# A change to a kernel

A Trainium2 kernel in raw Bass. Each change is traced through the code before it is run; then its result is given, and at the end why.

## The inputs

From the reference program:

~~~python
kernel_name = 'mk_flamingo_gated_d2_seqx_r4_4ac92a'
~~~

The reference program's inputs, by name, type and shape:

~~~text
x: float32 [8, 256, 256]
ctx_1024: float32 [8, 120, 256]
mask_Bx1xS2_bk0: bool [8, 1, 120]
mask_SxS2_fk0: float32 [256, 120]
mask_BxS2_bf0: bool [8, 120]
g_xattn: float32 [2]
g_ffn: float32 [2]
L0_xattn_Wq: float32 [256, 256]
L0_xattn_bq: float32 [256]
L0_xattn_Wk: float32 [256, 256]
L0_xattn_bk: float32 [256]
L0_xattn_Wv: float32 [256, 256]
L0_xattn_bv: float32 [256]
L0_xattn_Wo: float32 [256, 256]
L0_xattn_bo: float32 [256]
L0_ffn_Wq: float32 [16, 64, 256]
L0_ffn_Wk: float32 [16, 64, 256]
L0_ffn_Wv: float32 [8, 64, 256]
L0_ffn_Ws: float32 [16, 8, 256]
L0_ffn_Wd: float32 [16, 8, 256]
L0_ffn_Wo: float32 [8, 256, 64]
L1_xattn_W_q: float32 [256, 256]
L1_xattn_b_q: float32 [256]
L1_xattn_W_k: float32 [256, 256]
L1_xattn_b_k: float32 [256]
L1_xattn_W_v: float32 [256, 256]
L1_xattn_b_v: float32 [256]
L1_xattn_W_o: float32 [256, 256]
L1_xattn_b_o: float32 [256]
L1_ffn_Wg: float32 [256, 12]
L1_ffn_Wup: float32 [12, 256, 1024]
L1_ffn_bup: float32 [12, 1024]
L1_ffn_Wdown: float32 [12, 1024, 256]
L1_ffn_bdown: float32 [12, 256]
~~~

## The kernel

This version passes the check below. Parts that the changes do not touch are left out, as marked.

~~~python
from contextlib import ExitStack
import numpy as np
import concourse.bass as bass
from concourse import mybir
from concourse.alu_op_type import AluOpType as ALU
ACT = mybir.ActivationFunctionType
AX_X = mybir.AxisListType.X
F32 = mybir.dt.float32
F16 = mybir.dt.float16
BF16 = mybir.dt.bfloat16
I32 = mybir.dt.int32
U8 = mybir.dt.uint8
P = 128
# ... lines 14 to 21 left out
B, SQ, D = 8, 256, 256
# ... lines 23 to 28 left out
TILES = B * SQ // P
TPB = SQ // P
# ... lines 31 to 47 left out
    last = None
# ... lines 49 to 51 left out
        last = pe.matmul(out, lhs[1], rhs[0], start=False, stop=(n == len(terms) - 1))
# ... lines 53 to 76 left out
SETUP_BANKS = 4
STRAIGHT_AFTER = 11
def setup_stage(nc, a, s):
    with ExitStack() as ctx:
# ... lines 81 to 92 left out
        ps = ctx.enter_context(nc.psum_tensor("setup_psum", [P, SETUP_BANKS + 1, 512], F32))
# ... lines 94 to 130 left out
        def _(act):
# ... lines 132 to 140 left out
            for g, (_, dst, _) in enumerate(groups):
                act.wait_ge(transposed, g + 1)
                act.activation(flat(dst[0]), ps[:, g % SETUP_BANKS, :], ACT.Copy, scale=SPLIT).then_inc(hi_made, 1)
# ... lines 144 to 152 left out
        def _(pool):
# ... lines 154 to 174 left out
            pool.dma_start(s.bdown[:], a["L1_ffn_bdown"]).then_inc(small_loaded, 16)
            pool.dma_start(s.causal[:], a["mask_SxS2_fk0"].rearrange("(t p) k -> p t k", p=P)).then_inc(small_loaded, 16)
        @block.tensor
        def _(pe):
            pe.wait_ge(ident_made, 1)
            for g, (src, _, load) in enumerate(groups):
# ... lines 181 to 183 left out
                for j in range(4):
                    last = pe.transpose(ps[:, g % SETUP_BANKS, j * P:(j + 1) * P], src[j], s.ident[:])
                last.then_inc(transposed, 1)
            pe.wait_ge(small_loaded, 16 * SMALL_LOADS)
            pe.transpose(ps[:, SETUP_BANKS, 0:8], rows[:], s.ident[0:8, 0:8])
            pe.transpose(ps[:, SETUP_BANKS, 8:8 + E1 * 8], rowsu[:], s.ident[0:E1 * 8, 0:E1 * 8]).then_inc(transposed, 1)
        @block.vector
        def _(dve):
# ... lines 192 to 194 left out
            for g, (_, dst, _) in enumerate(groups):
# ... lines 196 to 200 left out
                dve.scalar_tensor_tensor(flat(dst[1]), ps[:, g % SETUP_BANKS, :], SPLIT, flat(dst[0]),
# ... lines 202 to 210 left out
            for w, scale in enumerate((1.0, DK ** -0.5)):
                dve.tensor_scalar(both(s.bqk[:])[:, :, w], both(ps[:, SETUP_BANKS, 0:8])[:, :, w], scale, None, ALU.mult)
            dve.tensor_reduce(s.odd_of[:], s.head_of[:].rearrange("p (j i) -> p i j", i=2), AX_X, ALU.add)
            dve.tensor_copy(s.bup[:], ps[:, SETUP_BANKS, 8:8 + E1 * 8].rearrange("p (e m) -> p e m", e=E1))
# ... lines 215 to 262 left out
def xattn_stage(nc, a, s, layer):
    t = f"x{layer}_"
    w = (s.w0, s.w1)[layer]
    with ExitStack() as ctx:
# ... lines 267 to 290 left out
        ps = ctx.enter_context(nc.psum_tensor(t + "ps", [P, 8, 512], F32))
        front, back = ps[:, 0, :], ps[:, 1, :]
        S = lambda u: ps[:, 2 + u % 2, 0:HG * SK].rearrange("p (h k) -> p h k", h=HG)
        PT = lambda u: ps[0:SK, 4 + u % 2, :].rearrange("p (h q) -> p h q", h=HG)
        O = lambda ti: ps[:, 6 + ti, 0:H * (DK + 1)].rearrange("p (h d) -> p h d", h=H)
# ... lines 296 to 512 left out
        def _(dve):
# ... lines 514 to 535 left out
            def evacuate(b, j):
                par = b % 2
                if j in XA_ACT:
                    dve.wait_ge(act_front, len(XA_ACT) * b + XA_ACT.index(j) + 1)
# ... lines 540 to 661 left out
def ffn_stage(nc, a, s):
# ... lines 663 to 668 left out
    with ExitStack() as ctx:
# ... lines 670 to 702 left out
        ps = ctx.enter_context(nc.psum_tensor(t + "ps", [P, 8, 512], F32))
        bank = lambda use: ps[:, USE[use] % 2, :]
        S = lambda h: ps[:, 2 + h % 2, :].rearrange("p (t k) -> p t k", t=TPB)
        PT = lambda h: ps[:, 4 + h % 2, :]
        O = lambda h: ps[:, 6 + (h // 2) % 2, 0:4 * VW].rearrange("p (h t d) -> p h t d", h=2, t=TPB)
# ... lines 708 to 1065 left out
        def _(dve):
# ... lines 1067 to 1148 left out
            def reciprocals(b, hp):
                h = 2 * hp
                dve.wait_ge(pv_done, H * b + h + 2)
                r = rs[hp % 2][:].rearrange("p (h t) -> p h t", h=2)
                dve.reciprocal(r, O(h)[:, :, :, DH]).then_inc(rs_done, 1)
            def back_lo(b, ti):
                use = b, (F_Z, ti)
                dve.wait_ge(act_high, HIGH[use] + 1)
                dve.tensor_tensor(zt[:, 1].rearrange("p c q -> p (c q)"), bank(use),
                                  zt[:, 0].rearrange("p c q -> p (c q)"), ALU.subtract).then_inc(z_done, 1)
            def update(b, ti):
                use, tile = (b, (F_OUT, ti)), TPB * b + ti
                dve.wait_ge(front_ready, USE[use] + 1)
                dve.scalar_tensor_tensor(s.x[:, tile, :], bank(use)[:, 0:D], s.tgu[:, 2:3], s.x[:, tile, :],
                                         ALU.mult, ALU.add).then_inc(out_done, 1)
                dve.wait_ge(out_done, tile + 1)
                tile_stats(dve, chain, s, tile)
            normalised_x(0)
            dve.wait_ge(made, 6)
            chain(dve.tensor_copy(rank16[:], s.rank[:, E1 - E0:E1]))
            for j in range(FF_FRONT - 1):
                if j == 0:
                    low_x(0)
                low(0, j)
                if j == 1:
                    dve.wait_ge(act_high, HIGH[0, (F_GATES, 0)] + 1)
                if j in GATE_STEPS:
                    gate_choice(GATE_STEPS.index(j))
                if j + 1 in VALUE_STEPS:
                    spread_values(0, VALUE_STEPS.index(j + 1))
            for b in range(B + 1):
                for h in range(H):
                    if b < B:
                        maxima(b, h)
                    if h == 0 and b < B - 1:
                        normalised_x(b + 1)
                    earlier(b, h, FF_LAG - 1, pt_part)
                    if h % 2 == 1:
                        if h >= 5 and b < B:
                            reciprocals(b, (h - 5) // 2)
                        elif h < 5 and b >= 1:
                            reciprocals(b - 1, (h - 5) // 2 + H // 2)
                    if h == 0 and b < B:
                        low(b, FF_FRONT - 1)
                    if h >= 1 and b < B - 1:
                        if h == 1:
                            low_x(b + 1)
                        low(b + 1, h - 1)
                    if b >= 1:
                        for ti in range(TPB):
                            if h == HEADS_STEPS[ti]:
                                heads_lo(b - 1, ti)
                            if h == MASK_STEPS[ti]:
                                spread_masks(b - 1, ti)
                            if h == SPLIT_STEPS[ti]:
                                back_lo(b - 1, ti)
                            if h == UPDATE_STEPS[ti]:
                                update(b - 1, ti)
                    if b < B - 1:
                        if h == GATE_STEPS[0]:
                            dve.wait_ge(act_high, HIGH[b + 1, (F_GATES, 0)] + 1)
                        if h in GATE_STEPS:
                            gate_choice(GATE_STEPS.index(h))
                        if h in VALUE_STEPS:
                            spread_values(b + 1, VALUE_STEPS.index(h))
            rsqrt_all(dve, Chain(dve, s.stage_step, RSQRT_LINKS, 1), s)
GATE_STEPS = [2, 3, 4, 5, 6]
VALUE_STEPS = [10, 11, 12, 13]
HEADS_STEPS = [4, 4]
MASK_STEPS = [7, 8]
M = HID // P
BT = TPB * P
NB = (TOP1 * TILES * P + E1 * (BT - 1)) // BT
CHOICES = TOP1 * TILES
UP_PAIRS = M // 2
LAST_TURN = (NB - 4) // 2
TOKENS = TILES * P
META = 1 + E1
WIDE = 272
RING = 6
# ... lines 1229 to 1234 stand in the diff
              "table_written", "out_based")
EXPERT_SEMS = ("up_hi", "up_split", "down_hi", "down_split", "turned", "xt_split", "u_ready",
               "h_gelu", "h_hi", "h_done", "y_ready", "y_done")
LOAD_SEMS = (*(f"{n}{i}" for n in ("u_loaded", "d_loaded", "y_added") for i in range(2)),
             *(f"x_loaded{i}" for i in range(RING)))
def run_blocks(eng, slot):
    for j in range(3):
        slot(j, j % 2, j // 2)
    with eng.Fori(1, LAST_TURN) as i:
        slot(2 * i + 1, 1, i)
        slot(2 * i + 2, 0, i + 1)
    for j in range(2 * LAST_TURN + 1, NB):
        slot(j, j % 2, j // 2)
def moe_stage(nc, a, s, out):
    t = "m_"
    rows_in = s.rows_in
    with ExitStack() as ctx:
        sb = lambda name, shape, dt=F32: ctx.enter_context(nc.sbuf_tensor(t + name, shape, dt))
        sems = {name: ctx.enter_context(nc.semaphore(t + name))
                for name in (*ROUTE_SEMS, *EXPERT_SEMS, *LOAD_SEMS)}
        sem = lambda name: sems[name]
        row_of = sb("row_of", [P, COLUMNS], I32)
        expert_of = sb("expert_of", [1, NB], I32)
        with ExitStack() as work:
            buf = lambda name, shape, dt=F32: work.enter_context(nc.sbuf_tensor(t + name, shape, dt))
            two = lambda name, shape, dt=F32: [buf(f"{name}{i}", shape, dt) for i in range(2)]
            uraw, draw = two("uraw", [P, C, HID]), two("draw", [P, M, D])
            us, dsp = two("us", [P, 2, C, HID], F16), two("ds", [P, 2, M, D], F16)
            xg = [buf(f"xg{i}", [P, TPB, WIDE]) for i in range(RING)]
            xt = two("xt", [P, 2, C, BT], F16)
            ps = work.enter_context(nc.psum_tensor(t + "ps", [P, 8, 512], F32))
            bue = two("bue", [P, M])
            weights = ExpertWeights(a, s, sem, uraw, draw, us, dsp, bue, expert_of)
            ident16 = buf("ident16", [P, P], F16)
            route(nc, s, t, sem, ps, xt, xg, rows_in, row_of, expert_of, weights, ident16, out)
            run_experts(nc, s, t, sem, work, ps, xg, xt, rows_in, row_of, ident16, out, weights)
def gather_rows(pool, j, sem, xg, rows_in, row_of):
    for ti in range(TPB):
        column = j * TPB + ti
        pool.indirect_dma_start(xg[j % RING][:, ti, :], None, rows_in[:, :],
                                bass.IndirectOffsetOnAxis(row_of[:, column:column + 1], 0)).then_inc(sem(f"x_loaded{j % RING}"), 16)
class ExpertWeights:
    def __init__(self, a, s, sem, uraw, draw, us, dsp, bue, expert_of):
        self.a, self.s, self.expert_of = a, s, expert_of
        self.uraw, self.draw, self.us, self.dsp, self.bue = uraw, draw, us, dsp, bue
        self.u_loaded = [sem(f"u_loaded{i}") for i in range(2)]
        self.d_loaded = [sem(f"d_loaded{i}") for i in range(2)]
        self.up_hi, self.up_split = sem("up_hi"), sem("up_split")
        self.down_hi, self.down_split = sem("down_hi"), sem("down_split")
        self.u_ready, self.y_ready = sem("u_ready"), sem("y_ready")
    def load_up(self, sp, j, par, turn=0, first=False):
        e = sp.value_load(self.expert_of[0:1, bass.ds(j, 1)], min_val=0, max_val=E1 - 1)
        if not first:
            sp.wait_ge(self.up_split, j + 1)
        sp.dma_start(self.uraw[par][:],
                     self.a["L1_ffn_Wup"][bass.ds(e, 1)].rearrange("o (c p) h -> (o p) c h", p=P)).then_inc(self.u_loaded[par], 16)
    def load_down(self, sp, j, par, turn=0, first=False):
        e = sp.value_load(self.expert_of[0:1, bass.ds(j, 1)], min_val=0, max_val=E1 - 1)
        if not first:
            sp.wait_ge(self.down_split, j + 1)
        sp.dma_start(self.draw[par][:],
                     self.a["L1_ffn_Wdown"][bass.ds(e, 1)].rearrange("o (m p) d -> (o p) m d", p=P)).then_inc(self.d_loaded[par], 16)
    def split_up_hi(self, act, j, par, turn, first=False):
        act.wait_ge(self.u_loaded[par], 16 * (turn + 1))
        if not first:
            act.wait_ge(self.u_ready, UP_PAIRS * (j + 1))
        act.activation(self.us[par][:, 0], self.uraw[par][:], ACT.Copy, scale=SPLIT).then_inc(self.up_hi, 1)
    def split_down_hi(self, act, j, par, turn, first=False):
        act.wait_ge(self.d_loaded[par], 16 * (turn + 1))
        if not first:
            act.wait_ge(self.y_ready, TPB * (j + 1))
        act.activation(self.dsp[par][:, 0], self.draw[par][:], ACT.Copy, scale=SPLIT).then_inc(self.down_hi, 1)
    def split_up_lo(self, dve, j, par, turn=0):
        e = dve.value_load(self.expert_of[0:1, bass.ds(j, 1)], min_val=0, max_val=E1 - 1)
        dve.tensor_copy(self.bue[par][:].unsqueeze(1), self.s.bup[:, bass.ds(e, 1), :])
        dve.wait_ge(self.up_hi, j + 1)
        dve.scalar_tensor_tensor(self.us[par][:, 1], self.uraw[par][:], SPLIT, self.us[par][:, 0],
                                 ALU.mult, ALU.subtract).then_inc(self.up_split, 1)
    def split_down_lo(self, dve, j, par, turn=0):
        dve.wait_ge(self.down_hi, j + 1)
        dve.scalar_tensor_tensor(self.dsp[par][:, 1], self.draw[par][:], SPLIT, self.dsp[par][:, 0],
                                 ALU.mult, ALU.subtract).then_inc(self.down_split, 1)
def route(nc, s, t, sem, ps, xt, xg, rows_in, row_of, expert_of, weights, ident16, out):
    xn_ready, xn_hi, xn_split = sem("xn_ready"), sem("xn_hi"), sem("xn_split")
    tr_ready, tr_done = sem("tr_ready"), sem("tr_done")
    gate_done = sem("gate_done")
    cw_exp, cwt_ready, cwt_done, b_ready, b_done = (
        sem("cw_exp"), sem("cwt_ready"), sem("cwt_done"), sem("b_ready"), sem("b_done"))
    dve_step = sem("dve_step")
    cw_ready, shifted = sem("cw_ready"), sem("shifted")
    masks_made = sem("masks_made")
    sel_ready = sem("sel_ready")
    counted = sem("counted")
    experts_ready = sem("experts_ready")
    hot_ready, map_ready, map_done = sem("hot_ready"), sem("map_ready"), sem("map_done")
    table_written, out_based = sem("table_written"), sem("out_based")
    with ExitStack() as prep:
        sb = lambda name, shape, dt=F32: prep.enter_context(nc.sbuf_tensor(t + name, shape, dt))
        two = lambda name, shape, dt=F32: [sb(f"{name}{i}", shape, dt) for i in range(2)]
        xn = sb("xn", [P, TILES, WIDE])
        limbs = xn[:].bitcast(F16)[:, :, 0:2 * D].rearrange("p t (l d) -> p t l d", l=2)
        xf = [xg[AHEAD + i][:, :, 0:D] for i in range(2)]
        token = sb("token", [P, TILES], I32)
        g, work, hit = (sb(n, [P, TILES, E1]) for n in ("g", "work", "hit"))
        chosen = sb("chosen", [P, TOP1, TILES, E1])
        picked = sb("picked", [P, TOP1, TILES, E1])
        sel, cw = sb("sel", [P, TILES, E1]), sb("cw", [P, TILES, E1])
        cw_out = xn[:, :, D + 1:D + META]
        sel16 = sb("sel16", [P, TILES, E1], F16)
        before, ones = sb("before", [P, P], F16), sb("ones", [P, P], F16)
        place = sb("place", [P, TILES, E1])
        top = sb("top", [P, 3, TILES])
        filled, blocks, sums = sb("filled", [P, E1], I32), sb("blocks", [P, E1]), two("sums", [P, SHIFT + E1])
        ends, start = sums[1][:, SHIFT:SHIFT + E1], sb("start", [P, E1])
        slot_f, slot_i = sb("slot_f", [P, CHOICES]), sb("slot_i", [P, CHOICES], I32)
        lane_i, column_i = sb("lane_i", [P, CHOICES], I32), sb("column_i", [P, CHOICES], I32)
        lane_2, column_2 = (sb(n, [P, CHOICES, 2], F16) for n in ("lane_2", "column_2"))
        lanes_i, lanes = sb("lanes_i", [P, P], I32), sb("lanes", [P, P], F16)
        row_i, row_2 = sb("row_i", [P, TILES], I32), sb("row_2", [P, TILES, 2], F16)
        lane_hot = sb("lane_hot", [P, CHOICES, P], F16)
        column_hot = weights.dsp[1][:].rearrange("p l m d -> p (l m d)")[:, 0:CHOICES * COLUMNS].rearrange(
            "p (n k) -> p n k", n=CHOICES)
        nth, nth_f = sb("nth", [1, NB], I32), sb("nth_f", [1, NB])
        past, expert_f = sb("past", [1, NB, E1]), sb("expert_f", [1, NB])
        cwt = sb("cwt", [E1, TILES * P])
        tr = lambda k: ps[:, k % 2, :].bitcast(F16)
        G = ps[:, 2, 0:TILES * E1].rearrange("p (t e) -> p t e", t=TILES)
        RANK = ps[:, 3, 0:TILES * E1].rearrange("p (t e) -> p t e", t=TILES)
# ... lines 1363 to 1369 stand in the diff
            chain = Chain(pool, masks_made)
            chain(pool.tensor_copy(ident16[:], s.ident[:]))
            pool.memset(ones[:], 1.0)
            chain(pool.memset(before[:], 1.0))
            chain(pool.iota(row_i[:], [[P, TILES]], base=1, channel_multiplier=1))
            chain(pool.iota(lanes_i[:], [[1, P]], base=0, channel_multiplier=0))
            pool.tensor_copy(row_2[:], bcast(row_i[:], 2))
            chain(pool.tensor_copy(lanes[:], lanes_i[:]))
            pool.iota(nth[:], [[1, NB]], base=0, channel_multiplier=0)
            pool.memset(xn[:, :, D + META:WIDE], 0.0)
            for i in range(2):
                pool.memset(sums[i][:, 0:SHIFT], 0.0)
            pool.iota(token[:], [[P, TILES]], base=0, channel_multiplier=1)
            pool.affine_select(out=before[:], in_=before[:], compare_op=ALU.is_ge, fill=0.0, base=-1,
                               pattern=[[1, P]], channel_multiplier=-1).then_inc(masks_made, 1)
            pool.wait_ge(table_written, 16)
            pool.wait_ge(map_done, 1)
            for j in range(AHEAD):
                gather_rows(pool, j, sem, xg, rows_in, row_of)
        @block.sync
        def _(sp):
            sp.wait_ge(cw_ready, 1)
            sp.dma_start(rows_in[1:1 + TOKENS, :].rearrange("(t p) d -> p t d", p=P), xn[:]).then_inc(table_written, 16)
            sp.wait_ge(experts_ready, 1)
            for j in range(2):
                weights.load_up(sp, j, j, first=True)
            for j in range(2):
                weights.load_down(sp, j, j, first=True)
            sp.wait_ge(b_done, B)
            sp.dma_start(out.rearrange("b (t p) d -> p (b t) d", p=P), s.x[:]).then_inc(out_based, 16)
        @block.scalar
        def _(act):
            def high_part(k):
                act.wait_ge(xn_ready, k + 1)
                act.activation(limbs[:, TPB * k:TPB * k + TPB, 0, :], xf[k % 2], ACT.Copy, scale=SPLIT).then_inc(xn_hi, 1)
            high_part(0)
            for k in range(B):
                if k + 1 < B:
                    high_part(k + 1)
                act.wait_ge(tr_ready, k + 1)
                if k >= 2:
                    act.wait_ge(gate_done, k - 1)
                act.activation(xt[k % 2][:].rearrange("p l c q -> p (l c q)"), tr(k), ACT.Copy).then_inc(tr_done, 1)
            act.wait_ge(shifted, 1)
            act.activation(work[:], work[:], ACT.Exp).then_inc(cw_exp, 1)
            for q in range(TILES // 4):
                act.wait_ge(cwt_ready, q + 1)
                act.activation(cwt[:, q * 512:(q + 1) * 512], CW_T(q), ACT.Copy).then_inc(cwt_done, 1)
            weights.split_up_hi(act, 0, 0, 0, first=True)
            weights.split_up_hi(act, 1, 1, 0, first=True)
            weights.split_down_hi(act, 0, 0, 0, first=True)
        @block.tensor
        def _(pe):
            def gate(k):
                pe.wait_ge(tr_done, k + 1)
                for ti in range(TPB):
                    last = matmul3(pe, G[:, TPB * k + ti, :],
# ... lines 1427 to 1432 stand in the diff
                if k >= 2:
                    pe.wait_ge(tr_done, k - 1)
                for hl in range(2):
                    for c in range(C):
                        for ti in range(TPB):
                            at = (hl * C + c) * SQ + ti * P
                            last = pe.transpose(tr(k)[:, at:at + P], limbs[:, TPB * k + ti, hl, c * P:(c + 1) * P], ident16[:])
                last.then_inc(tr_ready, 1)
                if k >= 1:
                    gate(k - 1)
            gate(B - 1)
            pe.wait_ge(masks_made, 6)
            pe.wait_ge(sel_ready, 1)
            pe.matmul(RANK, before[:], sel16[:], start=True, stop=False)
            for tile in range(TILES - 1):
                pe.matmul(RANK[:, tile + 1:, :], ones[:], bcast_mid(sel16[:, tile, :], TILES - 1 - tile),
                          start=False, stop=(tile == TILES - 2))
            for tile in range(TILES):
                last = pe.matmul(TOTAL, ones[:], sel16[:, tile, :], start=(tile == 0), stop=(tile == TILES - 1))
            last.then_inc(counted, 1)
            pe.wait_ge(cw_ready, 1)
            for q in range(TILES // 4):
                if q >= 2:
                    pe.wait_ge(cwt_done, q - 1)
# ... lines 1457 to 1476 stand in the diff
            dve.scalar_tensor_tensor(limbs[:, tiles, 1, :], xf[k % 2], SPLIT, limbs[:, tiles, 0, :],
                                     ALU.mult, ALU.subtract).then_inc(xn_split, 1)
        @block.vector
        def _(dve):
            chain = Chain(dve, dve_step)
            dve.sem_inc(weights.up_split, 2)
            dve.sem_inc(weights.down_split, 2)
            for k in range(B):
                if k >= 2:
                    dve.wait_ge(xn_split, k - 1)
                for ti in range(TPB):
                    tile = TPB * k + ti
                    ins = dve.tensor_scalar(xf[k % 2][:, ti, :], s.x[:, tile, :], s.mv[:, tile, 0:1],
                                            s.rstd[:, tile:tile + 1], ALU.subtract, ALU.mult)
                ins.then_inc(xn_ready, 1)
                if k >= 1:
                    lo_part(dve, k - 1)
            lo_part(dve, B - 1)
            dve.wait_ge(gate_done, B)
            chain(dve.tensor_scalar(g[:], G, UNSPLIT, None, ALU.mult))
            src = g[:]
            for r in range(TOP1):
                most = top[:, min(r, 1), :]
                chain(dve.tensor_reduce(most, src, AX_X, ALU.max))
                chain(dve.tensor_tensor(hit[:], src, bcast(most, E1), ALU.is_equal))
                chain(dve.tensor_tensor(hit[:], hit[:], bcast_mid(s.rank[:], TILES), ALU.mult))
                chain(dve.tensor_reduce(top[:, 2, :], hit[:], AX_X, ALU.max))
                chain(dve.tensor_tensor(chosen[:, r], hit[:], bcast(top[:, 2, :], E1), ALU.is_equal))
                if r < TOP1 - 1:
                    chain(dve.scalar_tensor_tensor(work[:], chosen[:, r], MASKED, src, ALU.mult, ALU.add))
                    src = work[:]
            chain(dve.tensor_tensor(sel[:], chosen[:, 0], chosen[:, 1], ALU.add))
            chain(dve.tensor_tensor(sel[:], sel[:], chosen[:, 2], ALU.add))
            dve.tensor_copy(sel16[:], sel[:]).then_inc(sel_ready, 1)
            dve.tensor_tensor(work[:], g[:], bcast(top[:, 0, :], E1), ALU.subtract).then_inc(shifted, 1)
            dve.wait_ge(masks_made, 6)
            dve.tensor_copy(nth_f[:], nth[:])
            dve.tensor_copy(xn[:, :, D].bitcast(I32), token[:])
            dve.wait_ge(cw_exp, 1)
            chain(dve.tensor_tensor(cw[:], work[:], sel[:], ALU.mult))
            chain(dve.tensor_reduce(top[:, 1, :], cw[:], AX_X, ALU.add))
            chain(dve.reciprocal(top[:, 2, :], top[:, 1, :]))
            chain(dve.tensor_scalar(top[:, 2, :], top[:, 2, :], s.tg[:, 3:4], None, ALU.mult))
            dve.tensor_tensor(cw_out, cw[:], bcast(top[:, 2, :], E1), ALU.mult).then_inc(cw_ready, 1)
            dve.wait_ge(counted, 1)
            chain(dve.tensor_scalar(filled[:], TOTAL, float(BT - 1), None, ALU.add))
            chain(dve.tensor_scalar(filled[:], filled[:], BT.bit_length() - 1, None, ALU.logical_shift_right))
            chain(dve.tensor_copy(blocks[:], filled[:]))
            chain(dve.tensor_copy(sums[1][:, SHIFT:], blocks[:]))
            for i, back in enumerate((1, 2, 4, 8)):
                chain(dve.tensor_tensor(sums[i % 2][:, SHIFT:], sums[1 - i % 2][:, SHIFT:],
                                        sums[1 - i % 2][:, SHIFT - back:SHIFT + E1 - back], ALU.add))
            chain(dve.tensor_tensor(start[:], ends, blocks[:], ALU.subtract))
            chain(dve.scalar_tensor_tensor(place[:], bcast_mid(start[:], TILES), float(BT), RANK, ALU.mult, ALU.add))
            chain(dve.tensor_tensor(picked[:].rearrange("p r t e -> p r (t e)"), chosen[:].rearrange("p r t e -> p r (t e)"),
                                    bcast_mid(place[:].rearrange("p t e -> p (t e)"), TOP1), ALU.mult))
            chain(dve.tensor_reduce(slot_f[:], picked[:].rearrange("p r t e -> p (r t) e"), AX_X, ALU.add))
            chain(dve.tensor_copy(slot_i[:], slot_f[:]))
            dve.tensor_scalar(lane_i[:], slot_i[:], P - 1, None, ALU.bitwise_and)
            chain(dve.tensor_scalar(column_i[:], slot_i[:], P.bit_length() - 1, None, ALU.logical_shift_right))
            dve.tensor_copy(lane_2[:], bcast(lane_i[:], 2))
            chain(dve.tensor_copy(column_2[:], bcast(column_i[:], 2)))
            chain(dve.tensor_tensor(past[:], bcast(nth_f[:], E1), bcast_mid(ends[0:1, :], NB), ALU.is_ge))
            chain(dve.tensor_reduce(expert_f[:], past[:], AX_X, ALU.add))
            dve.tensor_scalar(expert_of[:], expert_f[:], float(E1 - 1), None, ALU.min).then_inc(experts_ready, 1)
            spread = lambda ap, k: ap.unsqueeze(2).to_broadcast([P, TILES, k, 2])
            counting = lambda k: lanes[:, 0:2 * k].rearrange("p (k d) -> p k d", d=2).unsqueeze(1).to_broadcast([P, TILES, k, 2])
            for r in range(TOP1):
                group = slice(r * TILES, (r + 1) * TILES)
                into = column_hot[:, group, :].rearrange("p n (k d) -> p n k d", d=2)
                chain(dve.tensor_tensor(into, counting(COLUMNS // 2), spread(column_2[:, group, :], COLUMNS // 2), ALU.is_equal))
                dve.tensor_tensor(lane_hot[:, group, :].rearrange("p n (k d) -> p n k d", d=2),
                                  counting(P // 2), spread(lane_2[:, group, :], P // 2), ALU.is_equal)
                dve.tensor_tensor(into, into, spread(row_2[:], COLUMNS // 2), ALU.mult).then_inc(hot_ready, 1)
            dve.wait_ge(map_ready, 1)
            dve.tensor_copy(row_of[:], MAP).then_inc(map_done, 1)
            dve.wait_ge(experts_ready, 1)
            weights.split_up_lo(dve, 0, 0)
            for q in range(B):
                pair = slice(TPB * q, TPB * q + TPB)
                dve.wait_ge(b_ready, q + 1)
                dve.tensor_tensor(s.x[:, pair, :], s.x[:, pair, :], BASE(q), ALU.add).then_inc(b_done, 1)
def run_experts(nc, s, t, sem, ctx, ps, xg, xt, rows_in, row_of, ident16, out, weights):
# ... lines 1560 to 1576 left out
    U = lambda q: ps[:, q, :].rearrange("p (m k) -> p m k", m=2)
    T = ps[:, UP_PAIRS, :].bitcast(F16)
    Y = lambda ti: ps[:, UP_PAIRS + 1 + ti, 0:D]
# ... lines 1580 to 1712 left out
def build(nc, a, out):
    s = Store()
    with ExitStack() as ctx:
# ... lines 1716 to 1739 left out
        s.bdown = sb("bdown", [E1, D])
# ... lines 1741 to 1785 left out
~~~

## The check

Each version is built for the chip and then run in the instruction-level simulator with its race detector on. The run must end, and the outputs must be finite and agree with the reference within bounds. A version can fail by a data race, a semaphore race, a deadlock, NaN or inf, wrong values, a read of memory that it has not written, or a refusal by the build. The simulator fills memory that was never written with NaN and refuses most reads of bytes that still belong to an earlier tile. The race detector takes semaphore waits and drains, with what follows from them, as order. Queue order serves between TensorE's matmuls and transposes, except in the row-tile case below; on another engine it does not order a compute instruction's write after an earlier compute instruction's read, whatever the distance. It also counts as data races, when nothing orders them, two engines on one PSUM bank and 32-partition quadrant, reads included; two matmuls from different row tiles of one tiling mode into one bank and quadrant; and two Pool instructions in which different Q7 cores both read or both write the same 16 partitions, the cores being counted from each operand's start partition. A wait on an engine's compute instruction covers its earlier compute instructions. Most reads of SBUF or PSUM bytes last written under another tensor's name are refused, padding included.

## Change 1, to the kernel above

~~~diff
--- before.py
+++ after.py
@@ -1229,6 +1229,7 @@
 AHEAD = 3
 COLUMNS = NB * TPB
 SHIFT = 8
+BASE_BANKS = 6
 ROUTE_SEMS = ("xn_ready", "xn_hi", "xn_split", "tr_ready", "tr_done", "gate_done", "cw_exp", "cwt_ready",
               "cwt_done", "b_ready", "b_done", "dve_step", "cw_ready", "shifted", "masks_made",
               "sel_ready", "counted", "experts_ready", "hot_ready", "map_ready", "map_done",
@@ -1363,7 +1364,7 @@
         TOTAL = ps[:, 4, 0:E1]
         CW_T = lambda q: ps[0:E1, 5 + q % 2, :]
         MAP = ps[:, 7, 0:COLUMNS]
-        BASE = lambda q: ps[:, q % 4, :].rearrange("p (t d) -> p t d", t=TPB)
+        BASE = lambda q: ps[:, q % BASE_BANKS, :].rearrange("p (t d) -> p t d", t=TPB)
         block = prep.enter_context(nc.Block())
         @block.gpsimd
         def _(pool):
@@ -1427,6 +1428,15 @@
                                    [(tuple(xt[k % 2][:, hl, c, ti * P:(ti + 1) * P] for hl in range(2)),
                                      tuple(s.wg[:, hl, c, :] for hl in range(2))) for c in range(C)])
                 last.then_inc(gate_done, 1)
+            def base_part(q):
+                if q % 2 == 0:
+                    pe.wait_ge(cwt_done, q // 2 + 1)
+                if q >= BASE_BANKS:
+                    pe.wait_ge(b_done, q - BASE_BANKS + 1)
+                for ti in range(TPB):
+                    tile = TPB * q + ti
+                    last = pe.matmul(BASE(q)[:, ti, :], cwt[:, tile * P:(tile + 1) * P], s.bdown[:], start=True, stop=True)
+                last.then_inc(b_ready, 1)
             pe.wait_ge(masks_made, 1)
             for k in range(B):
                 pe.wait_ge(xn_split, k + 1)
@@ -1457,20 +1467,15 @@
                 for ti in range(4):
                     last = pe.transpose(CW_T(q)[:, ti * P:(ti + 1) * P], cw_out[:, 4 * q + ti, :], s.ident[:])
                 last.then_inc(cwt_ready, 1)
+            for q in range(BASE_BANKS):
+                base_part(q)
             for n in range(CHOICES):
                 if n % TILES == 0:
                     pe.wait_ge(hot_ready, n // TILES + 1)
                 last = pe.matmul(MAP, lane_hot[:, n, :], column_hot[:, n, :], start=(n == 0), stop=(n == CHOICES - 1))
             last.then_inc(map_ready, 1)
-            for q in range(B):
-                if q % 2 == 0:
-                    pe.wait_ge(cwt_done, q // 2 + 1)
-                if q >= 4:
-                    pe.wait_ge(b_done, q - 3)
-                for ti in range(TPB):
-                    tile = TPB * q + ti
-                    last = pe.matmul(BASE(q)[:, ti, :], cwt[:, tile * P:(tile + 1) * P], s.bdown[:], start=True, stop=True)
-                last.then_inc(b_ready, 1)
+            for q in range(BASE_BANKS, B):
+                base_part(q)
         def lo_part(dve, k):
             tiles = slice(TPB * k, TPB * k + TPB)
             dve.wait_ge(xn_hi, k + 1)
~~~

### Trace

1. The diff, hunk by hunk.
   - Hunk 1 adds `BASE_BANKS = 6`.
   - Hunk 2 changes `BASE(q)` from PSUM bank `q % 4` to bank `q % BASE_BANKS`. Banks 4 and 5 come into use for BASE.
   - Hunk 3 adds the PE closure `base_part(q)`. It waits on `cwt_done` and `b_done`, runs two matmuls into `BASE(q)`, and increments `b_ready`.
   - Hunk 4 places `base_part(0..5)` after the CW_T transposes and before the MAP matmuls. `base_part(6)` and `base_part(7)` stay after MAP.

2. Constants. B = 8, SQ = 256, P = 128, so TILES = 16 and TPB = 2. The loop `for q in range(TILES // 4)` runs for q = 0..3. Banks by use: `tr` 0 and 1, G 2, RANK 3, TOTAL 4, CW_T 5 and 6 (`5 + q % 2`), MAP 7. BASE(0..5) takes banks 0..5, BASE(6) takes bank 0 and BASE(7) bank 1. One BASE tile is TPB*D = 512 fp32 values, a whole bank, on all 128 partitions.

3. Semaphore counts. `b_ready` rises once per q in order 0..7, and DVE waits `b_ready, q + 1`. In `base_part(6)` PE waits `b_done >= 1`, and in `base_part(7)` `b_done >= 2`. The `cwt_done` waits are 1 at q = 0, 2 at q = 2, 3 at q = 4 and 4 at q = 6. ACT reaches four increments, one per CW_T copy. The totals agree with the constants, and SP's `sp.wait_ge(b_done, B)` still sees 8.

4. Can the new order deadlock? PE at `base_part(0..5)` needs `cwt_done` up to 3. ACT supplies it after `cwt_ready`, which PE raised earlier. ACT also waits on `shifted`, and DVE raises that before needing anything from MAP. `base_part(6)` needs `b_done >= 1`. DVE gives that after `map_ready`, which PE raises just before `base_part(6)`, and after `split_up_lo(0)`, which waits on `up_hi`. ACT raises `up_hi` after the `cwt` copies and the SP load, and that load depends only on `experts_ready` from DVE. No cycle appears.

5. Banks 0 and 1: is `tr` still being read by ACT when BASE(0) and BASE(1) write? `gate(B - 1)` waits `tr_done >= 8`, and this precedes on the same PE queue. ACT's last reads of both banks are therefore over. Closed.

6. Bank 2: G is read by `dve.tensor_scalar(g[:], G, ...)`. PE waits `cw_ready >= 1` before the CW_T transposes, and DVE raises `cw_ready` well after that read. A wait on an engine's compute instruction covers its earlier compute instructions, so BASE(2) is ordered after the G read. Closed.

7. Bank 5: CW_T(0) and CW_T(2) lie there and ACT copies them. `base_part(4)` waits `cwt_done >= 3`, which is the copy of q = 2. `base_part(5)` follows on the PE queue, so both reads of bank 5 are over. CW_T(3) is in bank 6, which BASE never uses, so ACT's last copy shares no bank with BASE(5). Closed.

8. Bank 3: who reads RANK and when? PE fills it before `counted`. DVE reads it in `dve.scalar_tensor_tensor(place[:], bcast_mid(start[:], TILES), float(BT), RANK, ...)`. That line stands after `dve.wait_ge(counted, 1)`, two `filled` operations, `blocks`, `sums`, four doubling steps and `start`. All of it comes after DVE has already raised `cw_ready`.
   - PE's path to BASE(3): `cw_ready >= 1`, transposes for q = 0..3 (with `cwt_done >= 1` and `>= 2` inside), then `cwt_done >= 1` at `base_part(0)` and `>= 2` at `base_part(2)`. `base_part(3)` has no wait of its own.
   - Does `cwt_done` carry DVE's RANK read? ACT's last waits before it are `shifted`, raised earlier than `cw_ready`, and `cwt_ready`, raised by PE. Neither follows the `place` operation.
   - In the unchanged order the matmuls of BASE stood after the MAP loop, whose `pe.wait_ge(hot_ready, n // TILES + 1)` is met only by DVE instructions after `place`. The move takes the BASE writes in front of that wait, and nothing replaces it.

   So BASE(3)'s write to bank 3 and DVE's read of RANK are unordered. It is one bank and all four quadrants, PE write against DVE read. The Trainium skill's page on PSUM says such a pair raises a collision and that the hardware does not arbitrate.

9. Bank 4: TOTAL is read by `dve.tensor_scalar(filled[:], TOTAL, float(BT - 1), ...)` after `counted`. BASE(4) writes bank 4 after `cwt_done >= 3`. DVE's `filled` is issued after `cw_ready`, and neither ACT nor PE waits on anything that follows it. By the same path the pair is unordered. In time it may run clean, since `filled` comes early on DVE, but between two engines the detector takes only semaphores and drains as order.

10. How close is the RANK pair in time? After `cw_ready`, DVE runs some ten small chained operations before `place`. PE in that span runs 16 transposes paced by ACT copies, then eight matmuls with K = E1 up to BASE(3). The two spans are comparable. Even where DVE happens to be first, no semaphore states it, so the finding does not hang on the schedule.

11. Remaining places. `cwt` is written under its own name by ACT before `base_part` reads it: q = 0, 1 read tiles 0..3, covered by `cwt_done >= 1`, and q = 4, 5 read tiles 8..11, covered by 3. `s.bdown` is loaded in the setup stage; its consumer is the same matmul as before. MAP in bank 7 never overlaps BASE. DVE reads BASE(q) after `b_ready`.

12. Weighing. The counts, the deadlock check and banks 0, 1, 2 and 5 close. Banks 3 and 4 stay open: the moved BASE(3) and BASE(4) matmuls lost the `hot_ready` wait that kept them behind DVE's reads of RANK and TOTAL. Overwritten RANK would also give wrong slots, but the detector would meet the unordered access first. The forecast is a data race on PSUM, bank 3 or 4.

Verdict before the run: it fails with a data race (chance of passing: 3 in 100).

### Result

The version failed with a data race.

~~~text
PsumBankConflict: PSUM bank conflict (core 0): PE WRITE(m_ps) and the earlier DVE READ(m_ps) both use PSUM bank 3, partitions 0-31, and nothing orders them: the earlier instruction is DVE instruction #1585 and engine PE is only synchronized with DVE instructions through #1575.
Prior Instruction I-19281 : DVE TensorScalarPtr wait:S[m_dve_step]>=33 out=[dt.float32@m_place_set:[[192, 128], [1, 192]]] in=[dt.float32@m_start_set:[[12, 128], [0, 16], [1, 12]], 256, dt.float32@m_ps_set+1536:[[4096, 128], [1, 192]]] op0=AluOpType.mult reverse0=False op1=AluOpType.add reverse1=False apply_transpose=False is_tensor_scalar_addr=False is_scalar_tensor_tensor=True is_tensor_tensor_scan=False negate_second_output=False  update:S[m_dve_step]++1
Current Instruction I-19099 :  PE Matmult out=[dt.float32@m_ps_set+1536:[[4096, 128], [1, 256]]] in=[dt.float32@bdown_set:[[256, 12], [1, 256]], dt.float32@m_cwt_set+768:[[2048, 12], [1, 128]]] start_tensor_calc=True stop_tensor_calc=True tile_size=(32, 128) tile_position=(0, 0) 
~~~

## Trying a fix

Step 8 found this fault. PE's Matmult at `m_ps_set+1536`, with `m_cwt_set+768`, is BASE(3) in bank 3; DVE #1585 is the `place` read of RANK. PE knows DVE only through #1575, `cw_ready`. Step 9's TOTAL read, #1576, is open too. `experts_ready` follows both.

~~~diff
--- before.py
+++ after.py
@@ -1432,4 +1432,6 @@
                 if q % 2 == 0:
                     pe.wait_ge(cwt_done, q // 2 + 1)
+                if q == 3:
+                    pe.wait_ge(experts_ready, 1)
                 if q >= BASE_BANKS:
                     pe.wait_ge(b_done, q - BASE_BANKS + 1)
~~~

DVE raises `experts_ready` once, after its reads of TOTAL and RANK, so the wait before BASE(3) also orders BASE(4) and BASE(5) on the PE queue. Everything DVE needs from PE up to there, ending in `counted`, is raised earlier, so no cycle forms. All six tiles still precede MAP. `cwt_done` already covers bank 5. The remaining risk lies in left-out lines that may use banks 4 and 5. Chance of passing: 94 in 100.

The patched version passed the check.

The run confirms that the wait on `experts_ready` before BASE(3) restores the missing order; the patched version was not run on a chip. The patch cures the fault in bank 3 and closes bank 4, and all six tiles still stand before MAP; bank 5 had no fault. The wait asks for more than the `place` read: it also holds BASE(3) to BASE(5) behind the ten DVE instructions from `picked` to `expert_of`. The worry about left-out lines did not come true in this run.

## Why change 1 failed

The deciding rule comes from the check: two engines on one PSUM bank and quadrant must be ordered by semaphores or drains. Before the change, the BASE matmuls stood behind `pe.wait_ge(hot_ready, n // TILES + 1)`, which protected RANK. The Trainium skill's PSUM page gives the same hazard as a `PSUM_COLLISION` on hardware, and an early write would also replace RANK, so a chip is at risk (not run).

The trace in hindsight. The forecast was right, and its cause is the reported one. Step 8 decided it, by asking what `cw_ready` and `cwt_done` carry.

Step 4 has a false word. It says the SP load "depends only on `experts_ready` from DVE"; `sp.wait_ge(cw_ready, 1)` and the issue of the table DMA stand before it on that queue too. No cycle follows from this.

Step 10's "The two spans are comparable" and step 9's "may run clean" are guesses about timing, which the result does not need.

The failing run settles bank 3. Bank 4, the second place named, was not reported; by the code it was open too, and in the patched version the wait at q = 3 stands before BASE(4) on the PE queue and covers it.

To carry over. When matmuls are moved ahead of another block on the PE queue, or given new PSUM banks, list the waits in that block and check, for each bank now written early, that a wait that remains or is added covers the last access to that bank by another engine, whether a read or a write.
